# A change to a kernel

A Trainium2 kernel in raw Bass. Each change is traced through the code before it is run; then its result is given, and at the end why.

## The inputs

From the reference program:

~~~python
kernel_name = 'mk_cond_seq_d1_seqx_r4_0dc797'
_drawn_inputs = setup_inputs
def setup_inputs(seed: int=0):
    np.random.seed(seed)
    _w = jnp.asarray
    def _rec_inputs():
        import jax
        import jax.numpy as jnp
        _rk = jax.random.key(seed)
        x = 1.648e-05 + 1 * jax.random.normal(jax.random.fold_in(_rk, 1), (32, 64, 288), jnp.float32)
        _lenS = 64 - jax.random.randint(jax.random.fold_in(_rk, 7), (32,), 0, max(1, 64 // 4) + 1, jnp.int32)
        _lenS2 = 64 - jax.random.randint(jax.random.fold_in(_rk, 8), (32,), 0, max(1, 64 // 4) + 1, jnp.int32)
        cond_1152 = 0.00914911 + 1.00357 * jax.random.normal(jax.random.fold_in(_rk, 11), (32, 288), jnp.float32)
        return (x, cond_1152)
    x, cond_1152 = _rec_inputs()
    def _L0_cond_setup():
        import jax, jax.numpy as jnp
        import numpy as np
        NUM_HEADS = 16
        NUM_EXPERTS = 4
        TOP_K = 2
        LN_EPS = 1e-06
        def _ln(h):
            mu = jnp.mean(h, axis=-1, keepdims=True)
            var = jnp.var(h, axis=-1, keepdims=True)
            return (h - mu) * jax.lax.rsqrt(var + LN_EPS)
        def _modulate(h, shift, scale):
            return h * (1.0 + scale[:, None, :]) + shift[:, None, :]
        key = jax.random.key(seed)
        ks = jax.random.split(key, 12)
        B, N, C = (8, 256, 288)
        H = 4 * C
        E = NUM_EXPERTS
        s = 0.02
        return {'x': jax.random.normal(ks[0], (B, N, C), jnp.float32), 'c': jax.random.normal(ks[1], (B, C), jnp.float32), 'w_adaln': jax.random.normal(ks[2], (C, 6 * C), jnp.float32) * s, 'b_adaln': jnp.zeros((6 * C,), jnp.float32), 'w_qkv': jax.random.normal(ks[3], (C, 3 * C), jnp.float32) * s, 'b_qkv': jnp.zeros((3 * C,), jnp.float32), 'w_proj': jax.random.normal(ks[4], (C, C), jnp.float32) * s, 'b_proj': jnp.zeros((C,), jnp.float32), 'w_gate': jax.random.normal(ks[5], (C, E), jnp.float32) * s, 'w1': jax.random.normal(ks[6], (E, C, H), jnp.float32) * s, 'b1': jnp.zeros((E, H), jnp.float32), 'w2': jax.random.normal(ks[7], (E, H, C), jnp.float32) * s, 'b2': jnp.zeros((E, C), jnp.float32)}
    _L0_cond_all = _L0_cond_setup()
    _L0_cond_in = {k: v for k, v in _L0_cond_all.items() if k in ('w_adaln', 'b_adaln', 'w_qkv', 'b_qkv', 'w_proj', 'b_proj', 'w_gate', 'w1', 'b1', 'w2', 'b2')}
    del _L0_cond_all
    return {'x': x, 'cond_1152': cond_1152, 'L0_cond_w_adaln': _L0_cond_in['w_adaln'], 'L0_cond_b_adaln': _L0_cond_in['b_adaln'], 'L0_cond_w_qkv': _L0_cond_in['w_qkv'], 'L0_cond_b_qkv': _L0_cond_in['b_qkv'], 'L0_cond_w_proj': _L0_cond_in['w_proj'], 'L0_cond_b_proj': _L0_cond_in['b_proj'], 'L0_cond_w_gate': _L0_cond_in['w_gate'], 'L0_cond_w1': _L0_cond_in['w1'], 'L0_cond_b1': _L0_cond_in['b1'], 'L0_cond_w2': _L0_cond_in['w2'], 'L0_cond_b2': _L0_cond_in['b2']}
def setup_inputs(seed=0):
    import zlib
    import numpy as np
    out = dict(_drawn_inputs(seed))
    spreads = {'L0_cond_b_adaln': (0.0, 0.425),
     'L0_cond_b_qkv': (0.0, 0.8),
     'L0_cond_b_proj': (0.0, 0.344),
     'L0_cond_b1': (0.0, 0.8),
     'L0_cond_b2': (0.0, 0.505)}
    factors = {'L0_cond_w_qkv': 7.832,
     'L0_cond_w_proj': 5.242,
     'L0_cond_w_gate': 2.843,
     'L0_cond_w1': 2.678}
    for name, (base, spread) in spreads.items():
        noise = np.random.default_rng([zlib.crc32(name.encode()), seed]).standard_normal(out[name].shape)
        drawn = base * np.exp(spread * noise) if base else spread * noise
        out[name] = jnp.asarray(drawn.astype(out[name].dtype))
    for name, factor in factors.items():
        out[name] = (out[name] * factor).astype(out[name].dtype)
    return out
~~~

## The kernel

This version passes the check below. Parts that the changes do not touch are left out, as marked.

~~~python
from contextlib import ExitStack
import concourse.bass as bass
from concourse import mybir
FP32 = mybir.dt.float32
FP32R = mybir.dt.float32r
I32 = mybir.dt.int32
BF16 = mybir.dt.bfloat16
ALU = mybir.AluOpType
ACT = mybir.ActivationFunctionType
AX = mybir.AxisListType
P = 128
PAIRS = [(0, 0), (0, 3), (3, 0), (1, 1), (1, 4), (4, 1), (2, 2)]
REST, LO = 2, 3
def adaln_moe_kernel(nc, x, cond, w_ada, b_ada, w_qkv, b_qkv, w_proj, b_proj, w_gate, w1, b1, w2, b2, out):
    B, N, C = x.shape
    E, _, H = w1.shape
    NH = 16
    HD = C // NH
    T = B * N
    NT = T // P
    TPC = 4
    NC = NT // TPC
    CT = TPC * P
    BPC = CT // N
    KF = C // P
    CR = C - KF * P
    KT = KF + 1
    REP = P // CR
    CX = KT * P
    HG = NH // 4
    HW = 32
    VW = HD + 1
    HJ = H // P
    SCALE = float(HD) ** -0.5
    EPS = 1e-6
    MODN = 6 * C // 4
    IT = 2
    IR = IT * P
    ITEMS = T // IR
    TOP = 2
    MOST = TOP * ITEMS + E - 1
# ... lines 42 to 47 stand in the diff
    x_v = x.rearrange("b n c -> (b n) c").rearrange("(i p) c -> p i c", p=P)
    out_v = out.rearrange("b n c -> (b n) c").rearrange("(i p) c -> p i c", p=P)
    SEQS = P // N
    mods_dram = nc.dram_tensor("mods_scratch", [B, 6 * C], FP32, kind="Internal").ap()
    rows_dram = nc.dram_tensor("rows_scratch", [E * REGION, XW], FP32, kind="Internal").ap()
    res_dram = nc.dram_tensor("results_scratch", [TOP * T + IR, C], FP32, kind="Internal").ap()
    res_v = res_dram[0:TOP * T, :].rearrange("(s i p) c -> p s i c", p=P, s=TOP)
    mods_v = mods_dram.rearrange("(i s) c -> s i c", s=SEQS)
    ctx = ExitStack()
    with ctx:
        def sb(name, shape, dt=FP32, scope=ctx):
            return scope.enter_context(nc.sbuf_tensor(name, shape, dt))
        def sem(name):
            return ctx.enter_context(nc.semaphore(name))
        ps = ctx.enter_context(nc.psum_tensor("ps", [P, 8, 512], FP32))
        x_sb = sb("x_sb", [P, NT, C])
        s_att = ExitStack()
# ... lines 65 to 76 stand in the diff
        tri = sb("tri", [P, E, E])
        before = sb("before", [P, P])
# ... lines 79 to 105 left out
        per_expert = sb("per_expert", [P, 3, E], I32)
        item_row = sb("item_row", [P, ALL_ITEMS], I32)
        sa = ExitStack()
        wqk = sb("wqk", [P, 5, 2 * NH, HW], FP32R, sa)
        wv = sb("wv", [P, 5, C], FP32R, sa)
        wp = sb("wp", [P, 5, C], FP32R, sa)
# ... lines 112 to 115 left out
        stats = sb("stats", [P, NT, 6], FP32, sa)
        mv = sb("mv", [P, NT, 2], FP32, sa)
        rstd = sb("rstd", [P, NT], FP32, sa)
# ... lines 119 to 121 left out
        mods1 = sb("mods1", [P, TPC, 2, C], FP32, sa)
        mods2 = sb("mods2", [P, TPC, 3, C], FP32, sa)
        y1 = sb("y1", [P, TPC, CX], FP32, sa)
# ... lines 125 to 127 left out
        va = sb("va", [P, TPC, NH, VW], FP32, sa)
        mpad = sb("mpad", [P, HG, P], FP32, sa)
        rden = sb("rden", [P, NH], FP32, sa)
# ... lines 131 to 151 stand in the diff
        hs = sb("hs", [P, 2, HJ, IR], FP32R)
        next_w = sb("next_w", [P, IT, 2 * E])
        item_w = sb("item_w", [P, IT])
        item_to = sb("item_to", [P, IT], I32)
# ... lines 156 to 171 stand in the diff
        wqk_ready, wv_ready, wp_ready, bqk_ready = map(sem, ("wqk_ready", "wv_ready", "wp_ready", "bqk_ready"))
        e_ready, s_ready, sT_done, sT_ready, mod_done, mod_ready = map(
            sem, ("e_ready", "s_ready", "sT_done", "sT_ready", "mod_done", "mod_ready"))
        var1_ready, rstd1_ready = sem("var1_ready"), sem("rstd1_ready")
        dve_chain, passed = sem("dve_chain"), sem("passed")
        y1_norm, y1_ready, t1_done, h1_hi, h1_ready = map(sem, ("y1_norm", "y1_ready", "t1_done", "h1_hi", "h1_ready"))
# ... lines 178 to 181 left out
        ot_done, ox_hi, ox_ready, pj_done, pj_read, x2_ready = map(
            sem, ("ot_done", "ox_hi", "ox_ready", "pj_done", "pj_read", "x2_ready"))
        var2_ready, rstd2_ready, y2_norm, y2_ready, t2_done, yT_ready = map(
            sem, ("var2_ready", "rstd2_ready", "y2_norm", "y2_ready", "t2_done", "yT_ready"))
# ... lines 186 to 193 stand in the diff
        block = ctx.enter_context(nc.Block())
        def upto(n):
            return n + 1
# ... lines 197 to 199 left out
        def wait_apart(eng, s, value):
            eng.wait_ge(s, value)
            eng.sem_inc(passed, 1)
# ... lines 203 to 208 left out
        SPLIT_LD = 16 * (REP + 1)
        def rep_last(ap, n):
            return ap[:, KF * P:C].unsqueeze(1).broadcast_to([ap.shape[0], n, CR])
# ... lines 212 to 237 left out
            assert n % 2 == 0 or not more
        def first_jobs():
# ... lines 240 to 283 stand in the diff
            spread(mods2, NC - 1, G_A, 3, ld_mods2)
            sp.wait_ge(mx_done, upto(NT))
            load_split(sp, w1_raw, w1[0], ld_w1)
# ... lines 287 to 304 left out
            def item(n):
                wait_apart(sp, t_done, upto(IT * n + IT))
                wait_apart(sp, next_kept, upto(n + 1))
# ... lines 308 to 343 stand in the diff
            pool.wait_ge(pool_chain, 1)
            nc.gpsimd.affine_select(out=ident[:], in_=ident[:], compare_op=ALU.not_equal, fill=1.0, base=0,
# ... lines 346 to 365 left out
            nc.gpsimd.iota(pad_rows[:, :, CX + E:XW].bitcast(I32), pattern=[[1, IT], [0, E]], base=TOP * T,
                           channel_multiplier=IT).then_inc(consts_ready, 1)
            nc.gpsimd.iota(token_i[:], pattern=[[P, NT]], base=0, channel_multiplier=1).then_inc(consts_ready, 1)
# ... lines 369 to 390 stand in the diff
                                        ALU.add).then_inc(pool_chain, 1)
                pool.wait_ge(pool_chain, links)
                nc.gpsimd.tensor_tensor(rstd2[:, t % 2:t % 2 + 1], rstd2[:, t % 2:t % 2 + 1], minus_half[:, 0:1],
# ... lines 394 to 398 left out
                nc.gpsimd.tensor_tensor(y2[:, t, C:CX].rearrange("p (r n) -> p r n", n=CR),
                                        rep_last(y, REP - 1), rep_last(mods2[:, t, 1, :], REP - 1),
                                        ALU.add).then_inc(pool_chain, 1)
# ... lines 402 to 413 stand in the diff
                    if t == TPC - 1:
                        send_rows(0, c)
# ... lines 416 to 418 left out
            def send_rows(h, c):
                wait_apart(pool, route_ready, upto(2 * c + h + 1))
                for i in (2 * h, 2 * h + 1):
                    for choice in range(TOP):
# ... lines 423 to 434 stand in the diff
            def item(n):
                wait_apart(pool, y_ready, upto(n + 1))
                for i in range(IT):
                    nc.gpsimd.indirect_dma_start(
                        res_dram, bass.IndirectOffsetOnAxis(ap=item_to[:, i:i + 1], axis=0), y_out[:, i, :],
# ... lines 440 to 450 stand in the diff
            for qk in range(2):
                for i in range(4):
                    act.dma_start(bqk[HW * i:HW * i + HD, qk, :],
                                  b_qkv[qk * C:(qk + 1) * C].rearrange("(g i d) -> i d g", i=4, d=HD)[i],
                                  allow_slow_non_contiguous=True).then_inc(ld_bqk, 16)
            act.dma_start(wg[:, 0:KF, :], w_gate[0:KF * P, :].rearrange("(k p) n -> p k n", p=P)).then_inc(ld_small, 16)
# ... lines 457 to 467 stand in the diff
                return copy(dst, ps[:, bank, 0:KT * P].rearrange("p (k t) -> p k t", t=P))
            def job(name, c, bank):
                kind, i = name
                if kind == "T1":
                    act.wait_ge(t1_done, upto(TPC * c + i + 1))
                    hi_of_tile(h1[:, 0:KT, P * i:P * (i + 1)], bank).then_inc(h1_hi, 1)
# ... lines 474 to 479 stand in the diff
                    if qk:
                        act.wait_ge(kblk_ready, upto(HG * c))
                        nc.scalar.activation(kTb[:, g, :], ps[:, bank, :], ACT.Identity, bias=bias,
                                             scale=1.0).then_inc(kTb_ready, 1)
                        nc.scalar.activation(kT[:, g, :], ps[:, bank, :], ACT.Identity, bias=bias,
                                             scale=1.0).then_inc(qk_read, 1)
# ... lines 486 to 516 left out
            with act.Fori(0, NC - 1) as c:
# ... lines 518 to 526 stand in the diff
                nc.scalar.activation(w2s[q][:, 0], w2_raw[:], ACT.Copy).then_inc(w2hi, 1)
            def prepare(n):
                for i in range(IT):
                    wait_apart(act, t_done, upto(IT * n + i + 1))
                    copy(xT[:, 0:KT, P * i:P * (i + 1)],
                         ps[:, 6 + i, 0:KT * P].rearrange("p (k t) -> p k t", t=P)).then_inc(xT_hi, 1)
            def expert(e, q):
                def item(n):
# ... lines 535 to 554 stand in the diff
                expert(2 * e + 1, 1)
        @block.vector
        def _(dve):
            V = nc.vector
            chain = [0, 0]
            def link(ins, base=0):
                chain[0] += 1
                ins.then_inc(dve_chain, 1)
                dve.wait_ge(dve_chain, base + chain[0])
            def split_weight(dst, raw, s):
                for k in range(KT):
                    last = V.tensor_copy(dst(k), raw(k))
                link(last)
                for k in range(KF):
                    V.tensor_tensor(dst(LO + k), raw(k), dst(k), ALU.subtract)
                for r in (1, 3):
                    rr = slice(CR * r, CR * (r + 1))
                    last = V.tensor_tensor(dst(REST)[rr], raw(KF)[rr], dst(REST)[rr], ALU.subtract)
                last.then_inc(s, 1)
            V.memset(sT[CR:CR + 1, KF, :], 1.0).then_inc(ident_ready, 1)
            dve.wait_ge(e_ready, 1)
# ... lines 576 to 611 stand in the diff
            link(V.tensor_copy(count[:], i_first[:, :, 0]))
# ... lines 613 to 758 left out
                        waiting = None
# ... lines 760 to 770 stand in the diff
                chunk(c, True, LINKS * c)
                assert chain[0] - before == LINKS, chain[0] - before
# ... lines 773 to 786 left out
            V.tensor_copy(per_expert[:, 1], i_before[:])
            link(V.tensor_copy(per_expert[:, 2], count[:]))
# ... lines 789 to 804 stand in the diff
                    lo_of_tile(xT[:, :, P * i:P * (i + 1)],
                               ps[:, 6 + i, 0:KT * P].rearrange("p (k t) -> p k t", t=P)).then_inc(xT_ready, 1)
# ... lines 807 to 809 left out
            def expert(e, q):
                def item(n):
                    dve.wait_ge(s2_done, upto(IT * n))
                    for j in range(HJ):
                        dve.wait_ge(gelu_done, upto(HJ * n + j + 1))
                        V.tensor_copy(hs[:, 0, j, :], h32[:, j % 2, :]).then_inc(h_hi, 1)
                        dve.wait_ge(h_hi, upto(HJ * n + j + 1))
                        V.tensor_tensor(hs[:, 1, j, :], h32[:, j % 2, :], hs[:, 0, j, :],
                                        ALU.subtract).then_inc(h_ready, 1)
                    wait_apart(dve, results_sent, upto(n))
                    wait_apart(dve, next_kept, upto(n + 1))
                    V.tensor_copy(item_w[:], next_w[:, :, bass.ds(e, 1)].rearrange("p i a -> p (i a)"))
                    V.tensor_copy(item_to[:], next_w[:, :, bass.ds(E + e, 1)].rearrange(
                        "p i a -> p (i a)").bitcast(I32)).then_inc(w_kept, 1)
                    wait_apart(dve, w_kept, upto(n + 1))
                    keep_next(n + 1)
                    prepare(n + 1)
                    for i in range(IT):
                        dve.wait_ge(s2_done, upto(IT * n + i + 1))
                        V.tensor_tensor(y_add[:, i, :], ps[:, 4 + i, 0:C],
                                        b2_b[:, bass.ds(e, 1), :].rearrange("p a c -> p (a c)"), ALU.add
                                        ).then_inc(y_read, 1)
                    wait_apart(dve, y_read, upto(IT * n + IT))
# ... lines 833 to 859 stand in the diff
            def split_matmul(out_ap, stat, mov):
                for n, (a, b) in enumerate(PAIRS):
                    last = M(out_ap, stat(a), mov(b), start=(n == 0), stop=(n == len(PAIRS) - 1))
                return last
            pe.wait_ge(ident_ready, 2)
            pe.wait_ge(s_ready, 1)
            for k in range(KT):
                n = P if k < KF else CR
                last = nc.tensor.transpose(ps[0:n, 0, B * k:B * (k + 1)], c_sb[:, 2, P * k:P * k + n], ident[0:B, 0:B])
            last.then_inc(sT_done, 1)
            pe.wait_ge(sT_ready, 1)
# ... lines 871 to 885 stand in the diff
                return last
# ... lines 887 to 892 left out
            def job(name, c, bank):
# ... lines 894 to 900 stand in the diff
                        pe.wait_ge(h1_ready, upto(TPC * c + TPC))
                    g, first_head = i % HG, (NH if i < HG else 0)
# ... lines 903 to 993 left out
            start_counts(pe, t1_done, qk_done, v_done, mx_done, mt_done, st_done, pv_done, ot_done, pj_done,
# ... lines 995 to 1006 stand in the diff
            def prepare(n):
                wait_apart(pe, ld_rows, 16 * n + 16)
                pe.wait_ge(xT_ready, upto(IT * n))
                for i in range(IT):
                    transpose_tile(xr[:, i, :], 6 + i).then_inc(t_done, 1)
            def expert(e, q):
# ... lines 1013 to 1020 stand in the diff
                    for i in range(IT):
                        rows = slice(P * i, P * (i + 1))
                        for j in range(HJ):
                            if i == 0:
                                pe.wait_ge(h_ready, upto(HJ * n + j + 1))
                            for k, (a, b) in enumerate(((0, 0), (0, 1), (1, 0))):
                                last = M(ps[:, 4 + i, 0:C], hs[:, a, j, rows], w2s[q][:, b, j, :],
# ... lines 1028 to 1033 stand in the diff
            prepare(0)
            with pe.Fori(0, E // 2) as e:
# ... lines 1036 to 1039 left out
def kernel(**inputs):
# ... lines 1041 to 1046 left out
    for name in _INS:
        a = _np.ascontiguousarray(inputs[name])
        arrays[f"in_{name}_dram"] = a
        args.append(nc.dram_tensor(f"in_{name}_dram", a.shape, _mybir.dt.from_np(a.dtype), kind="ExternalInput").ap())
# ... lines 1051 to 1054 left out
~~~

## The check

Each version is built for the chip and then run in the instruction-level simulator with its race detector on. The run must end, and the outputs must be finite and agree with the reference within bounds. A version can fail by a data race, a semaphore race, a deadlock, NaN or inf, wrong values, a read of memory that it has not written, or a refusal by the build. The simulator fills memory that was never written with NaN and refuses most reads of bytes that still belong to an earlier tile.

## Change 1, to the kernel above

~~~diff
--- before.py
+++ after.py
@@ -42,6 +42,8 @@
     ALL_ITEMS = MOST + ITEMS + 1
     REGION = T + 2 * IR
     XW = CX + 2 * E
+    FT = 2
+    SLOTS = 4
     FAR = 2.0 ** 15
     assert E * REGION < FAR
     SH_A, SC_A, G_A, SH_M, SC_M, G_M = (k * C for k in range(6))
@@ -65,12 +67,25 @@
         kblk = sb("kblk", [P, HG, BPC, 4, N], BF16, s_att)
         pT = sb("pT", [P, 4, HG, N], FP32, s_att)
         s_att.close()
+        s_low = ExitStack()
+        res_low = sb("res_low", [P, NT, C], FP32, s_low)
+        s_low.close()
         w1_raw = sb("w1_raw", [P, KT, H])
         w2_raw = sb("w2_raw", [P, HJ, C])
         stage_flat = w1_raw[:].rearrange("p k h -> p (k h)")
         assert 4 * C <= H
         wqkv_raw = stage_flat[:, 0:3 * C * KT].rearrange("p (k n) -> p k n", k=KT)
         wp_raw = stage_flat[:, 3 * C * KT:4 * C * KT].rearrange("p (k n) -> p k n", k=KT)
+        s0 = ExitStack()
+        w_ada_sb = sb("w_ada_sb", [P, KT, 6 * C], FP32, s0)
+        s0.close()
+        w1s = [sb("w1s_0", [P, 5, HJ, P], FP32R)]
+        s_qk = ExitStack()
+        qT = sb("qT", [P, HG, CT], FP32, s_qk)
+        kT = sb("kT", [P, HG, CT], FP32, s_qk)
+        qTb = sb("qTb", [P, HG, CT], BF16, s_qk)
+        s_qk.close()
+        w2s = [sb("w2s_0", [P, 2, HJ, C], FP32R)]
         ident = sb("ident", [P, P])
         b1_sb = sb("b1_sb", [P, E, HJ])
         minus_half = sb("minus_half", [P, NT])
@@ -131,21 +146,15 @@
         o_sb = sb("o_sb", [P, 2, CX], FP32, sa)
         ox = sb("ox", [P, 2, 5, P], FP32R, sa)
         pj = sb("pj", [P, 2, C], FP32, sa)
-        s0 = ExitStack()
-        w_ada_sb = sb("w_ada_sb", [P, KT, 6 * C], FP32, s0)
         assert 9 * C + KT * B <= TPC * 3 * C
         mods2_flat = mods2[:].rearrange("p i k c -> p (i k c)")
         mod_sb = mods2_flat[0:B, 0:6 * C]
         c_sb = mods2_flat[0:B, 6 * C:9 * C].rearrange("b (k c) -> b k c", c=C)
         sT = mods2_flat[:, 9 * C:9 * C + KT * B].rearrange("p (k b) -> p k b", b=B)
-        s0.close()
-        qT = sb("qT", [P, HG, CT], FP32, sa)
-        kT = sb("kT", [P, HG, CT], FP32, sa)
-        qTb = sb("qTb", [P, HG, CT], BF16, sa)
         kTb = sb("kTb", [P, HG, CT], BF16, sa)
         sa.close()
-        w1s = [sb(f"w1s_{q}", [P, 5, HJ, P], FP32R) for q in range(2)]
-        w2s = [sb(f"w2s_{q}", [P, 2, HJ, C], FP32R) for q in range(2)]
+        w1s.append(sb("w1s_1", [P, 5, HJ, P], FP32R))
+        w2s.append(sb("w2s_1", [P, 2, HJ, C], FP32R))
         xr = sb("xr", [P, IT, XW])
         xT = sb("xT", [P, 5, IR], FP32R)
         h32 = sb("h32", [P, 2, IR])
@@ -156,16 +165,17 @@
         y_add = sb("y_add", [P, IT, C])
         y_out = sb("y_out", [P, IT, C])
         b2_b = sb("b2_b", [P, E, C])
-        gm = sb("gm", [P, 2, TPC, C])
-        res = sb("res", [P, 2, TOP, TPC, C])
+        gm = sb("gm", [P, NT, C])
+        res = sb("res", [P, SLOTS, FT, C])
         ld_c, ld_ada, ld_x, ld_qkv, ld_wp = map(sem, ("ld_c", "ld_ada", "ld_x", "ld_qkv", "ld_wp"))
         ld_bqk, ld_small, ld_b1, ld_w1, ld_w2 = map(sem, ("ld_bqk", "ld_small", "ld_b1", "ld_w1", "ld_w2"))
         ld_mods1, ld_mods2, ld_b2, mods_out, stored = map(
             sem, ("ld_mods1", "ld_mods2", "ld_b2", "mods_out", "stored"))
         ld_rows, pads_out, scattered = sem("ld_rows"), sem("pads_out"), sem("scattered")
         rows_out, rows_sent, results_sent = sem("rows_out"), sem("rows_sent"), sem("results_sent")
-        ld_res = [sem("ld_res0"), sem("ld_res1")]
-        ld_gm = [sem("ld_gm0"), sem("ld_gm1")]
+        ld_res = [sem(f"ld_res{k}") for k in range(SLOTS)]
+        ld_low, low_gated, low_added = sem("ld_low"), sem("low_gated"), sem("low_added")
+        ld_gm, ld_x0 = sem("ld_gm"), sem("ld_x0")
         router_chain = sem("router_chain")
         pool_chain, ident_ready, bias_set, consts_ready, pads_ready = map(
             sem, ("pool_chain", "ident_ready", "bias_set", "consts_ready", "pads_ready"))
@@ -186,8 +196,8 @@
         lg_done, lg_ready, rmax_ready, rexp_ready, sel_ready, rt_done, rt_read, route_ready, items_ready = map(
             sem, ("lg_done", "lg_ready", "rmax_ready", "rexp_ready", "sel_ready", "rt_done", "rt_read",
                   "route_ready", "items_ready"))
-        w1hi, w1_ready, w2hi, w2_ready, t_done, xT_hi, xT_ready, next_kept = map(
-            sem, ("w1hi", "w1_ready", "w2hi", "w2_ready", "t_done", "xT_hi", "xT_ready", "next_kept"))
+        w1hi, w1_ready, w1_rest, w2hi, w2_ready, t_done, xT_hi, xT_ready, next_kept = map(
+            sem, ("w1hi", "w1_ready", "w1_rest", "w2hi", "w2_ready", "t_done", "xT_hi", "xT_ready", "next_kept"))
         h_hi, w_kept = sem("h_hi"), sem("w_kept")
         s1_done, gelu_done, h_ready, s2_done, y_read, y_ready, res_ready = map(
             sem, ("s1_done", "gelu_done", "h_ready", "s2_done", "y_read", "y_ready", "res_ready"))
@@ -240,44 +250,49 @@
             jobs = [("T1", i) for i in range(4)] + [("QK", i) for i in range(8)] + [("V", 0)]
             return [(j, 0, 3 - n % 2) for n, j in enumerate(jobs)]
         ROWS_OUT = 16 * TOP * TPC
-        def over_items(eng, e, item, between=None):
+        def unit_slot(j):
+            half = j // 4 % 2
+            return ps[:, j % 4, IR * half:IR * (half + 1)]
+        def over_items(eng, e, item, *between):
             eng.wait_ge(items_ready, 1)
             items = eng.value_load(per_expert[0:1, 0, bass.ds(e, 1)], min_val=0, max_val=ITEMS)
             first = eng.value_load(per_expert[0:1, 1, bass.ds(e, 1)], min_val=0, max_val=MOST)
-            start = 0
-            if between is not None:
-                start = 2
-                for k in range(start):
-                    with eng.If(items > k):
-                        item(first + k)
-                    between(k, first)
-            with eng.Fori(start, ITEMS) as k:
+            for k, work in enumerate(between):
+                with eng.If(items > k):
+                    item(first + k)
+                work(first)
+            with eng.Fori(len(between), ITEMS) as k:
                 with eng.If(k < items):
                     item(first + k)
         @block.sync
         def _(sp):
             sp.dma_start(c_sb[:, 0, :], cond).then_inc(ld_c, 16)
+            sp.dma_start(x_sb[:, 0:TPC, :], x_v[:, 0:TPC, :]).then_inc(ld_x0, 16)
             sp.dma_start(w_ada_sb[:, 0:KF, :],
                          w_ada[0:KF * P, :].rearrange("(k p) n -> p k n", p=P)).then_inc(ld_ada, 16)
             sp.dma_start(w_ada_sb[0:CR, KF, :], rows_rep(w_ada)).then_inc(ld_ada, 16)
             sp.dma_start(w_ada_sb[CR:CR + 1, KF, :], b_ada.unsqueeze(0)).then_inc(ld_ada, 16)
-            for c in range(NC):
+            for c in range(1, NC):
                 sp.dma_start(x_sb[:, TPC * c:TPC * (c + 1), :],
                              x_v[:, TPC * c:TPC * (c + 1), :]).then_inc(ld_x, 16)
-            sp.wait_ge(mod_ready, 1)
-            sp.dma_start(mods_dram, mod_sb).then_inc(mods_out, 16)
-            sp.wait_ge(mods_out, 16)
+            def send_modulation(half):
+                sp.wait_ge(mod_ready, half + 1)
+                cols = slice(2 * MODN * half, 2 * MODN * (half + 1))
+                sp.dma_start(mods_dram[:, cols], mod_sb[:, cols]).then_inc(mods_out, 16)
+                sp.wait_ge(mods_out, 16 * (half + 1))
             def spread(dst, c, first, n, s):
                 for q in range(SEQS):
                     sp.dma_start(dst[N * q:N * (q + 1)],
                                  mods_v[q, bass.ds(TPC * c, TPC), first:first + n * C].rearrange(
                                      "i (k c) -> i k c", c=C).partition_broadcast(N)).then_inc(s, 16)
+            send_modulation(0)
             spread(mods1, 0, SH_A, 2, ld_mods1)
+            send_modulation(1)
             with sp.Fori(0, NC - 1) as c:
                 sp.wait_ge(x2_ready, upto(TPC * c))
                 sp.wait_ge(y2_ready, upto(TPC * c))
                 spread(mods2, c, G_A, 3, ld_mods2)
-                sp.wait_ge(y1_ready, upto(c + 1))
+                sp.wait_ge(y1_ready, upto(TPC * c + TPC))
                 spread(mods1, c + 1, SH_A, 2, ld_mods1)
             sp.wait_ge(y2_ready, upto(NT - TPC))
             sp.wait_ge(x2_ready, upto(NT - TPC))
@@ -308,36 +323,40 @@
                 load_rows(n + 1)
             def load_next(e):
                 sp.wait_ge(w1_ready, upto(e + 1))
+                sp.wait_ge(w1_rest, upto(2 * e + 2))
                 load_split(sp, w1_raw, w1[bass.ds(e + 1, 1), :, :].rearrange("a c h -> (a c) h"), ld_w1)
                 sp.wait_ge(w2_ready, upto(e + 1))
                 sp.dma_start(w2_raw[:, :, :],
                              w2[bass.ds(e + 1, 1), :, :].rearrange("a (p j) c -> (a p) j c", j=HJ)).then_inc(ld_w2, 16)
             load_next(0)
             with sp.Fori(0, E - 2) as e:
-                over_items(sp, e, item, lambda k, first: load_next(e + 1) if k == 1 else None)
-            with sp.Fori(E - 2, E) as e:
-                over_items(sp, e, item)
+                over_items(sp, e, item, lambda first: None, lambda first: None, lambda first: load_next(e + 1))
+            over_items(sp, E - 2, item)
+            sp.wait_ge(w1_ready, upto(E))
+            sp.wait_ge(w1_rest, upto(2 * E))
+            sp.wait_ge(w2_ready, upto(E))
+            before_last = sp.value_load(per_expert[0:1, 1, E - 1:E], min_val=0, max_val=MOST)
+            wait_apart(sp, results_sent, upto(before_last))
             for c in range(NC):
-                if c == 0:
-                    items = sp.value_load(per_expert[0:1, 0, E - 1:E], min_val=0, max_val=ITEMS)
-                    first = sp.value_load(per_expert[0:1, 1, E - 1:E], min_val=0, max_val=MOST)
-                    sp.wait_ge(results_sent, upto(items + first))
-                if c >= 2:
-                    sp.wait_ge(res_ready, c - 1)
-                for choice in range(TOP):
-                    sp.dma_start(res[:, c % 2, choice],
-                                 res_v[:, choice, TPC * c:TPC * (c + 1), :]).then_inc(ld_res[c % 2], 16)
+                tiles = slice(TPC * c, TPC * (c + 1))
+                sp.dma_start(res_low[:, tiles], res_v[:, 0, tiles, :]).then_inc(ld_low, 16)
                 for q in range(SEQS):
-                    sp.dma_start(gm[N * q:N * (q + 1), c % 2, :, :],
-                                 mods_v[q, TPC * c:TPC * (c + 1), G_M:G_M + C].partition_broadcast(N)
-                                 ).then_inc(ld_gm[c % 2], 16)
-                if c >= 1:
-                    sp.wait_ge(res_ready, c)
-                    sp.dma_start(out_v[:, TPC * (c - 1):TPC * c, :],
-                                 x_sb[:, TPC * (c - 1):TPC * c, :]).then_inc(stored, 16)
-            sp.wait_ge(res_ready, NC)
-            sp.dma_start(out_v[:, TPC * (NC - 1):NT, :], x_sb[:, TPC * (NC - 1):NT, :]).then_inc(stored, 16)
-            sp.wait_ge(stored, 16 * NC)
+                    sp.dma_start(gm[N * q:N * (q + 1), tiles, :],
+                                 mods_v[q, tiles, G_M:G_M + C].partition_broadcast(N)).then_inc(ld_gm, 16)
+            over_items(sp, E - 1, item)
+            items = sp.value_load(per_expert[0:1, 0, E - 1:E], min_val=0, max_val=ITEMS)
+            sp.wait_ge(results_sent, upto(items + before_last))
+            def load_results(k):
+                sp.dma_start(res[:, k % SLOTS], res_v[:, 1, FT * k:FT * (k + 1), :]).then_inc(ld_res[k % SLOTS], 16)
+            for k in range(SLOTS):
+                load_results(k)
+            for k in range(NT // FT):
+                sp.wait_ge(res_ready, k + 1)
+                sp.dma_start(out_v[:, FT * k:FT * (k + 1), :],
+                             x_sb[:, FT * k:FT * (k + 1), :]).then_inc(stored, 16)
+                if k + SLOTS < NT // FT:
+                    load_results(k + SLOTS)
+            sp.wait_ge(stored, 16 * (NT // FT))
         @block.gpsimd
         def _(pool):
             nc.gpsimd.memset(ident[:], 0.0).then_inc(pool_chain, 1)
@@ -369,22 +388,24 @@
             nc.gpsimd.iota(first_i[:], pattern=[[REGION, E], [IR, ITEMS]], base=0,
                            channel_multiplier=0).then_inc(consts_ready, 1)
             nc.gpsimd.iota(number_i[:], pattern=[[1, ALL_ITEMS]], base=0, channel_multiplier=0).then_inc(consts_ready, 1)
-            pool.wait_ge(var1_ready, 1)
-            nc.gpsimd.tensor_scalar(rstd[:], mv[:, :, 1], EPS, None, ALU.add).then_inc(pool_chain, 1)
-            pool.wait_ge(pool_chain, 4)
-            nc.gpsimd.tensor_tensor(rstd[:], rstd[:], minus_half[:], ALU.pow).then_inc(rstd1_ready, 1)
-            def modulate1(c):
+            def rstd1(tiles, n, links):
+                pool.wait_ge(var1_ready, n)
+                nc.gpsimd.tensor_scalar(rstd[:, tiles], mv[:, tiles, 1], EPS, None, ALU.add).then_inc(pool_chain, 1)
+                pool.wait_ge(pool_chain, links)
+                nc.gpsimd.tensor_tensor(rstd[:, tiles], rstd[:, tiles], minus_half[:, tiles],
+                                        ALU.pow).then_inc(rstd1_ready, 1)
+            def modulate1(c, links):
                 pool.wait_ge(ld_mods1, 16 * SEQS * c + 16 * SEQS)
-                pool.wait_ge(y1_norm, upto(TPC * c + TPC))
-                nc.gpsimd.tensor_tensor(y1[:, :, 0:C], y1[:, :, 0:C], mods1[:, :, 1, :], ALU.mult).then_inc(pool_chain, 1)
-            def modulate1_shift(c, links):
-                pool.wait_ge(pool_chain, links)
-                nc.gpsimd.tensor_tensor(y1[:, :, C:CX].rearrange("p i (r n) -> p i r n", n=CR),
-                                        y1[:, :, KF * P:C].unsqueeze(2).broadcast_to([P, TPC, REP - 1, CR]),
-                                        mods1[:, :, 0, KF * P:C].unsqueeze(2).broadcast_to([P, TPC, REP - 1, CR]),
-                                        ALU.add).then_inc(pool_chain, 1)
-                pool.wait_ge(pool_chain, links + 1)
-                nc.gpsimd.tensor_tensor(y1[:, :, 0:C], y1[:, :, 0:C], mods1[:, :, 0, :], ALU.add).then_inc(y1_ready, 1)
+                for i in range(TPC):
+                    y = y1[:, i, 0:C]
+                    pool.wait_ge(y1_norm, upto(TPC * c + i + 1))
+                    nc.gpsimd.tensor_tensor(y, y, mods1[:, i, 1, :], ALU.mult).then_inc(pool_chain, 1)
+                    pool.wait_ge(pool_chain, links + 2 * i + 1)
+                    nc.gpsimd.tensor_tensor(y1[:, i, C:CX].rearrange("p (r n) -> p r n", n=CR),
+                                            rep_last(y, REP - 1), rep_last(mods1[:, i, 0, :], REP - 1),
+                                            ALU.add).then_inc(pool_chain, 1)
+                    pool.wait_ge(pool_chain, links + 2 * i + 2)
+                    nc.gpsimd.tensor_tensor(y, y, mods1[:, i, 0, :], ALU.add).then_inc(y1_ready, 1)
             def tile_norm(t, c, links):
                 wait_apart(pool, var2_ready, upto(TPC * c + t + 1))
                 nc.gpsimd.tensor_scalar(rstd2[:, t % 2:t % 2 + 1], mv2[:, t % 2, 1:2], EPS, None,
@@ -402,12 +423,11 @@
                 pool.wait_ge(pool_chain, links + 2)
                 nc.gpsimd.tensor_tensor(y, y, mods2[:, t, 1, :], ALU.add).then_inc(y2_ready, 1)
             def chunk(c, more):
-                links = 6 + LINKS * c
+                links = BEFORE + LINKS * c
                 pool.wait_ge(ld_mods2, 16 * SEQS * c + 16 * SEQS)
                 if more:
-                    modulate1(c + 1)
-                    modulate1_shift(c + 1, links + 1)
-                    links += 2
+                    modulate1(c + 1, links)
+                    links += 2 * TPC
                 for t in range(TPC):
                     tile_norm(t, c, links + 1)
                     links += 3
@@ -423,12 +443,14 @@
                         nc.gpsimd.indirect_dma_start(
                             rows_dram, bass.IndirectOffsetOnAxis(ap=places[:, choice, i, 0:1], axis=0), y2[:, i, :],
                             None).then_inc(rows_out, 16)
-            LINKS = 2 + 3 * TPC
-            modulate1(0)
-            modulate1_shift(0, 5)
+            LINKS = 5 * TPC
+            BEFORE = 5 + 2 * TPC
+            rstd1(slice(0, TPC), 1, 4)
+            modulate1(0, 4)
             for weight_split in (wqk_ready, wv_ready, wp_ready):
                 pool.wait_ge(weight_split, 1)
             nc.gpsimd.memset(kblk[:], 0.0).then_inc(kblk_zero, 1)
+            rstd1(slice(TPC, NT), 2, BEFORE)
             with pool.Fori(0, NC - 1) as c:
                 chunk(c, True)
             chunk(NC - 1, False)
@@ -440,11 +462,38 @@
                         None).then_inc(scattered, 16)
                 wait_apart(pool, scattered, 16 * IT * n + 16 * IT)
                 pool.sem_inc(results_sent, 1)
-            with pool.Fori(0, E) as e:
-                over_items(pool, e, item)
+            w1_in = w1_raw[:].rearrange("p k (q j) -> p k j q", j=HJ)
+            def expert(e, q):
+                def rest_lo(first):
+                    wait_apart(pool, w1hi, upto(KT * e + 2 * KT))
+                    for r in (1, 3):
+                        rr = slice(CR * r, CR * (r + 1))
+                        nc.gpsimd.tensor_tensor(w1s[1 - q][rr, REST], w1_in[rr, KF], w1s[1 - q][rr, REST],
+                                                ALU.subtract).then_inc(w1_rest, 1)
+                    wait_apart(pool, w1_rest, upto(2 * e + 4))
+                def w2_lo(first):
+                    wait_apart(pool, w2hi, upto(e + 2))
+                    nc.gpsimd.tensor_tensor(w2s[1 - q][:, 1], w2_raw[:], w2s[1 - q][:, 0],
+                                            ALU.subtract).then_inc(w2_ready, 1)
+                over_items(pool, e, item, lambda first: None, rest_lo, w2_lo)
+            def add_low(c):
+                if c == 0:
+                    pool.wait_ge(ld_low, 16 * NC)
+                    pool.wait_ge(ld_gm, 16 * SEQS * NC)
+                tiles = slice(TPC * c, TPC * (c + 1))
+                nc.gpsimd.tensor_tensor(res_low[:, tiles], res_low[:, tiles], gm[:, tiles], ALU.mult).then_inc(low_gated, 1)
+                pool.wait_ge(low_gated, c + 1)
+                nc.gpsimd.tensor_tensor(x_sb[:, tiles], x_sb[:, tiles], res_low[:, tiles], ALU.add).then_inc(low_added, 1)
+            with pool.Fori(0, E // 2 - 1) as e:
+                expert(2 * e, 0)
+                expert(2 * e + 1, 1)
+            expert(E - 2, 0)
+            over_items(pool, E - 1, item, *[lambda first, c=c: add_low(c) for c in range(NC)])
         @block.scalar
         def _(act):
             load_split(act, wqkv_raw, w_qkv, ld_qkv)
+            act.wait_ge(ld_c, 16)
+            nc.scalar.activation(c_sb[:, 1, :], c_sb[:, 0, :], ACT.Exp, scale=-1.0).then_inc(e_ready, 1)
             act.dma_start(bv_b[:], b_qkv[2 * C:3 * C].partition_broadcast(P)).then_inc(ld_small, 16)
             act.dma_start(bp_b[:], b_proj.partition_broadcast(P)).then_inc(ld_small, 16)
             act.wait_ge(bias_set, 2)
@@ -457,11 +506,6 @@
             act.dma_start(wg[0:CR, KF, :], rows_rep(w_gate)).then_inc(ld_small, 16)
             load_split(act, wp_raw, w_proj, ld_wp)
             act.dma_start(b1_sb[:], b1.rearrange("e (p j) -> p e j", j=HJ)).then_inc(ld_b1, 16)
-            act.wait_ge(ld_c, 16)
-            nc.scalar.activation(c_sb[:, 1, :], c_sb[:, 0, :], ACT.Exp, scale=-1.0).then_inc(e_ready, 1)
-            act.wait_ge(bqk_ready, 1)
-            act.wait_ge(mod_ready, 1)
-            act.wait_ge(mods_out, 16)
             def copy(dst, src):
                 return nc.scalar.activation(dst, src, ACT.Copy)
             def hi_of_tile(dst, bank):
@@ -474,6 +518,7 @@
                 elif kind == "QK":
                     qk, g = (1, i) if i < HG else (0, i - HG)
                     if i == 0:
+                        act.wait_ge(bqk_ready, 1)
                         act.wait_ge(st_done, upto(TPC * c))
                     act.wait_ge(qk_done, upto(2 * HG * c + i + 1))
                     bias = bqk[:, qk, g:g + 1]
@@ -518,9 +563,9 @@
                 chunk(c, True)
             chunk(NC - 1, False)
             w1_in = w1_raw[:].rearrange("p k (q j) -> p k j q", j=HJ)
-            def w1_hi(e, q):
+            def w1_hi(e, q, slots):
                 wait_apart(act, ld_w1, SPLIT_LD * e + SPLIT_LD)
-                for k in range(KT):
+                for k in slots:
                     nc.scalar.activation(w1s[q][:, k], w1_in[:, k], ACT.Copy).then_inc(w1hi, 1)
             def w2_hi(e, q):
                 wait_apart(act, ld_w2, 16 * e + 16)
@@ -535,20 +580,24 @@
                     for j in range(HJ):
                         act.wait_ge(s1_done, upto(HJ * n + j + 1))
                         wait_apart(act, h_ready, upto(HJ * n + max(j - 1, 0)))
-                        nc.scalar.activation(h32[:, j % 2, :], ps[:, j % 4, 0:IR], ACT.Gelu_apprx_tanh,
+                        nc.scalar.activation(h32[:, j % 2, :], unit_slot(j), ACT.Gelu_apprx_tanh,
                                              bias=b1_sb[:, bass.ds(e, 1), j:j + 1].rearrange("p a b -> p (a b)"),
                                              ).then_inc(gelu_done, 1)
                     prepare(n + 1)
-                def split_next(k, first):
+                def next_w1(first, slots):
                     with act.If(e < E - 1):
                         wait_apart(act, s2_done, upto(IT * first))
-                        (w1_hi, w2_hi)[k](e + 1, 1 - q)
-                over_items(act, e, item, split_next)
+                        w1_hi(e + 1, 1 - q, slots)
+                def next_w2(first):
+                    with act.If(e < E - 1):
+                        w2_hi(e + 1, 1 - q)
+                over_items(act, e, item, lambda first: next_w1(first, (0, 1)), lambda first: next_w1(first, (REST,)),
+                           next_w2)
             act.wait_ge(ld_b1, 16)
+            w1_hi(0, 0, (0, 1, REST))
+            w2_hi(0, 0)
             act.wait_ge(items_ready, 1)
             act.wait_ge(rows_sent, upto(NC))
-            w1_hi(0, 0)
-            w2_hi(0, 0)
             prepare(0)
             with act.Fori(0, E // 2) as e:
                 expert(2 * e, 0)
@@ -576,36 +625,45 @@
             link(V.tensor_scalar(c_sb[:, 1, :], c_sb[:, 1, :], 1.0, None, ALU.add))
             link(V.reciprocal(c_sb[:, 2, :], c_sb[:, 1, :]))
             V.tensor_tensor(c_sb[:, 2, :], c_sb[:, 2, :], c_sb[:, 0, :], ALU.mult).then_inc(s_ready, 1)
+            dve.wait_ge(sT_done, 1)
+            V.tensor_copy(sT[:, 0:KF, :], ps[:, 0, 0:KF * B].rearrange("p (k b) -> p k b", b=B))
+            V.tensor_copy(sT[0:CR, KF, :], ps[0:CR, 0, KF * B:KT * B]).then_inc(sT_ready, 1)
+            def stats1(tiles):
+                for t in tiles:
+                    last = V.bn_stats(stats[:, t, :], x_sb[:, t, :])
+                link(last)
+                for t in tiles:
+                    last = V.bn_aggr(mv[:, t, :], stats[:, t, :])
+                last.then_inc(var1_ready, 1)
+            def modulation(half):
+                dve.wait_ge(mod_done, half + 1)
+                cols = slice(2 * MODN * half, 2 * MODN * (half + 1))
+                link(V.tensor_copy(mod_sb[:, cols].rearrange("b (g n) -> b g n", n=MODN),
+                                   ps[0:B, 4 + 2 * half:6 + 2 * half, 0:MODN]))
+                scale = mod_sb[:, (SC_A, SC_M)[half]:(SC_A, SC_M)[half] + C]
+                V.tensor_scalar(scale, scale, 1.0, None, ALU.add).then_inc(mod_ready, 1)
+            dve.wait_ge(ld_x0, 16)
+            stats1(range(TPC))
             dve.wait_ge(ld_qkv, SPLIT_LD)
             dve.wait_ge(pads_ready, 2)
             qk_raw = wqkv_raw[:, :, 0:2 * C].rearrange("p k (h d) -> p k h d", d=HD)
             split_weight(lambda s: wqk[:, s, :, 0:HD], lambda k: qk_raw[:, k], wqk_ready)
-            dve.wait_ge(sT_done, 1)
-            V.tensor_copy(sT[:, 0:KF, :], ps[:, 0, 0:KF * B].rearrange("p (k b) -> p k b", b=B))
-            V.tensor_copy(sT[0:CR, KF, :], ps[0:CR, 0, KF * B:KT * B]).then_inc(sT_ready, 1)
+            modulation(0)
             split_weight(lambda s: wv[:, s, :], lambda k: wqkv_raw[:, k, 2 * C:3 * C], wv_ready)
-            dve.wait_ge(mod_done, 1)
-            link(V.tensor_copy(mod_sb.rearrange("b (g n) -> b g n", n=MODN), ps[0:B, 1:5, 0:MODN]))
-            V.tensor_scalar(mod_sb[:, SC_A:SC_A + C], mod_sb[:, SC_A:SC_A + C], 1.0, None, ALU.add)
-            V.tensor_scalar(mod_sb[:, SC_M:SC_M + C], mod_sb[:, SC_M:SC_M + C], 1.0, None,
-                            ALU.add).then_inc(mod_ready, 1)
-            dve.wait_ge(ld_x, 16 * NC)
-            for t in range(NT):
-                last = V.bn_stats(stats[:, t, :], x_sb[:, t, :])
-            link(last)
-            for t in range(NT):
-                last = V.bn_aggr(mv[:, t, :], stats[:, t, :])
-            last.then_inc(var1_ready, 1)
             dve.wait_ge(ld_bqk, 8 * 16)
             V.tensor_scalar(bqk[:, 0, :], bqk[:, 0, :], SCALE, None, ALU.mult).then_inc(bqk_ready, 1)
-            dve.wait_ge(ld_wp, SPLIT_LD)
-            split_weight(lambda s: wp[:, s, :], lambda k: wp_raw[:, k, :], wp_ready)
+            def rest_of_start():
+                dve.wait_ge(ld_wp, SPLIT_LD)
+                split_weight(lambda s: wp[:, s, :], lambda k: wp_raw[:, k, :], wp_ready)
+                modulation(1)
+                dve.wait_ge(ld_x, 16 * (NC - 1))
+                stats1(range(TPC, NT))
+                dve.wait_ge(ld_small, 4 * 16)
+            dve.wait_ge(consts_ready, 9)
             dve.wait_ge(rstd1_ready, 1)
-            dve.wait_ge(consts_ready, 9)
-            dve.wait_ge(ld_small, 4 * 16)
             start_counts(dve, kblk_ready, y1_norm, h1_ready, v_ready, red_done, add_done, o_ready, ox_ready, pj_read,
                          x2_ready, var2_ready, y2_norm, lg_ready, rmax_ready, sel_ready, rt_read, route_ready,
-                         h_ready, xT_ready, next_kept, y_read, y_ready, w1_ready, w2_ready)
+                         h_ready, xT_ready, next_kept, y_read, y_ready, w1_ready, w1_rest, w2_ready)
             V.tensor_copy(token[:], token_i[:])
             V.tensor_copy(i_number[:], number_i[:])
             link(V.tensor_copy(i_first[:], first_i[:]))
@@ -760,11 +818,13 @@
             norm1(0)
             for name, c, bank in first_jobs():
                 if name == ("QK", 0):
+                    rest_of_start()
                     dve.wait_ge(kblk_zero, 1)
                 if not (name[0] == "QK" and name[1] >= HG):
                     job(name, c, bank, 0)
             neg_max(0, 0)
             add_max(0, 0)
+            dve.wait_ge(rstd1_ready, 2)
             LINKS = 4 * TPC + 2 * 8
             before = chain[0]
             with dve.Fori(0, NC - 1) as c:
@@ -789,16 +849,10 @@
             dve.sem_inc(items_ready, 1)
             w1_in = w1_raw[:].rearrange("p k (q j) -> p k j q", j=HJ)
             def w1_lo(e, q):
-                dve.wait_ge(w1hi, upto(KT * e + KT))
+                dve.wait_ge(w1hi, upto(KT * e + KF))
                 for k in range(KF):
-                    V.tensor_tensor(w1s[q][:, LO + k], w1_in[:, k], w1s[q][:, k], ALU.subtract)
-                for r in (1, 3):
-                    rr = slice(CR * r, CR * (r + 1))
-                    last = V.tensor_tensor(w1s[q][rr, REST], w1_in[rr, KF], w1s[q][rr, REST], ALU.subtract)
+                    last = V.tensor_tensor(w1s[q][:, LO + k], w1_in[:, k], w1s[q][:, k], ALU.subtract)
                 last.then_inc(w1_ready, 1)
-            def w2_lo(e, q):
-                dve.wait_ge(w2hi, upto(e + 1))
-                V.tensor_tensor(w2s[q][:, 1], w2_raw[:], w2s[q][:, 0], ALU.subtract).then_inc(w2_ready, 1)
             def prepare(n):
                 for i in range(IT):
                     dve.wait_ge(xT_hi, upto(IT * n + i + 1))
@@ -833,27 +887,31 @@
                     for i in range(IT):
                         ins = V.tensor_scalar(y_out[:, i, :], y_add[:, i, :], item_w[:, i:i + 1], None, ALU.mult)
                     ins.then_inc(y_ready, 1)
-                def split_next(k, first):
+                def next_w1(first):
                     with dve.If(e < E - 1):
-                        (w1_lo, w2_lo)[k](e + 1, 1 - q)
-                over_items(dve, e, item, split_next)
+                        w1_lo(e + 1, 1 - q)
+                over_items(dve, e, item, next_w1)
             start_counts(dve, h_hi, w_kept)
+            w1_lo(0, 0)
+            dve.wait_ge(w1hi, upto(KT))
+            for r in (1, 3):
+                rr = slice(CR * r, CR * (r + 1))
+                V.tensor_tensor(w1s[0][rr, REST], w1_in[rr, KF], w1s[0][rr, REST], ALU.subtract).then_inc(w1_rest, 1)
+            dve.wait_ge(w2hi, upto(1))
+            V.tensor_tensor(w2s[0][:, 1], w2_raw[:], w2s[0][:, 0], ALU.subtract).then_inc(w2_ready, 1)
             dve.wait_ge(rows_sent, upto(NC))
-            w1_lo(0, 0)
-            w2_lo(0, 0)
             keep_next(0)
             prepare(0)
             dve.wait_ge(ld_b2, 16 * E)
             with dve.Fori(0, E // 2) as e:
                 expert(2 * e, 0)
                 expert(2 * e + 1, 1)
-            for c in range(NC):
-                tiles = slice(TPC * c, TPC * (c + 1))
-                dve.wait_ge(ld_res[c % 2], 16 * TOP * (c // 2 + 1))
-                dve.wait_ge(ld_gm[c % 2], 16 * SEQS * (c // 2 + 1))
-                link(V.tensor_tensor(res[:, c % 2, 0], res[:, c % 2, 0], res[:, c % 2, 1], ALU.add))
-                link(V.tensor_tensor(gm[:, c % 2], gm[:, c % 2], res[:, c % 2, 0], ALU.mult))
-                V.tensor_tensor(x_sb[:, tiles, :], x_sb[:, tiles, :], gm[:, c % 2], ALU.add).then_inc(res_ready, 1)
+            dve.wait_ge(low_added, NC)
+            for k in range(NT // FT):
+                tiles = slice(FT * k, FT * (k + 1))
+                dve.wait_ge(ld_res[k % SLOTS], 16 * (k // SLOTS + 1))
+                link(V.tensor_tensor(res[:, k % SLOTS], res[:, k % SLOTS], gm[:, tiles], ALU.mult))
+                V.tensor_tensor(x_sb[:, tiles, :], x_sb[:, tiles, :], res[:, k % SLOTS], ALU.add).then_inc(res_ready, 1)
         @block.tensor
         def _(pe):
             M = nc.tensor.matmul
@@ -871,15 +929,12 @@
             pe.wait_ge(ld_ada, 3 * 16)
             for g in range(4):
                 cols = slice(MODN * g, MODN * (g + 1))
-                o = ps[0:B, 1 + g, 0:MODN]
+                o = ps[0:B, 4 + g, 0:MODN]
                 for k in range(KT):
                     n = P if k < KF else CR + 1
                     last = M(o, sT[0:n, k, :], w_ada_sb[0:n, k, cols], start=(k == 0), stop=(k == KF))
-            last.then_inc(mod_done, 1)
-            pe.wait_ge(wqk_ready, 1)
-            pe.wait_ge(wv_ready, 1)
-            pe.wait_ge(wp_ready, 1)
-            pe.wait_ge(ld_small, 4 * 16)
+                if g % 2 == 1:
+                    last.then_inc(mod_done, 1)
             def transpose_tile(rows, bank):
                 for k in range(KT):
                     last = nc.tensor.transpose(ps[:, bank, P * k:P * (k + 1)], rows[:, P * k:P * (k + 1)], ident[:])
@@ -894,7 +949,7 @@
                 kind, i = name
                 n = upto(TPC * c + i + 1)
                 if kind == "T1":
-                    pe.wait_ge(y1_ready, upto(c + 1))
+                    pe.wait_ge(y1_ready, n)
                     transpose_tile(y1[:, i, :], bank).then_inc(t1_done, 1)
                 elif kind == "QK":
                     if i == 0:
@@ -995,12 +1050,18 @@
                          t2_done, lg_done, rt_done, t_done, s1_done, s2_done)
             done = []
             for name, c, bank in first_jobs():
+                if name == ("QK", 0):
+                    pe.wait_ge(wqk_ready, 1)
+                if name == ("V", 0):
+                    pe.wait_ge(wv_ready, 1)
                 done.append((name, c))
                 if len(done) > 2:
                     wait_read(*done[-3])
                 job(name, c, bank)
             max_scores(0, 0)
             move_max(0, 0)
+            pe.wait_ge(wp_ready, 1)
+            pe.wait_ge(ld_small, 4 * 16)
             with pe.Fori(0, NC - 1) as c:
                 chunk(c, True)
             chunk(NC - 1, False)
@@ -1013,8 +1074,8 @@
                 def item(n):
                     pe.wait_ge(xT_ready, upto(IT * n + IT))
                     for j in range(HJ):
-                        pe.wait_ge(gelu_done, upto(HJ * n + max(j - 3, 0)))
-                        split_matmul(ps[:, j % 4, 0:IR], lambda a: w1s[q][:, a, j, :],
+                        pe.wait_ge(gelu_done, upto(HJ * n + max(j - 7, 0)))
+                        split_matmul(unit_slot(j), lambda a: w1s[q][:, a, j, :],
                                      lambda b: xT[:, b, :]).then_inc(s1_done, 1)
                     prepare(n + 1)
                     pe.wait_ge(y_read, upto(IT * n))
@@ -1028,6 +1089,7 @@
                                          start=(j == 0 and k == 0), stop=(j == HJ - 1 and k == 2))
                         last.then_inc(s2_done, 1)
                 pe.wait_ge(w1_ready, upto(e + 1))
+                pe.wait_ge(w1_rest, upto(2 * e + 2))
                 pe.wait_ge(w2_ready, upto(e + 1))
                 over_items(pe, e, item)
             pe.wait_ge(items_ready, 1)
~~~

### Trace

1. The diff in order.
 - Constants: `FT = 2`, `SLOTS = 4`.
 - Layout: `res_low` under `w1_raw`/`w2_raw`; `w_ada_sb` under `w1s_0`; `qT`, `kT`, `qTb` under `w2s_0`; `gm` and `res` reshaped.
 - Semaphores: four `ld_res`, single `ld_gm`, and `ld_x0`, `ld_low`, `low_gated`, `low_added`, `w1_rest`.
 - `unit_slot` (half banks of PSUM 0-3) and `over_items(*between)`.
 - SP: modulation in halves, `load_next` after the third item, early low results, ring of four for the rest.
 - Pool: `rstd1` twice, `modulate1` per tile, `rest_lo`, `w2_lo`, `add_low`.
 - ACT: earlier exp, three waits removed, w1 split in two parts, `unit_slot` read.
 - DVE: `stats1`, `modulation(half)`, `rest_of_start`, shorter `w1_lo`, new tail.
 - PE: modulation into banks 4-7, waits moved, `max(j - 7, 0)`.

2. Sizes: T=2048, NT=16, NC=4, KT=3, HJ=9, IR=256, E=4, SEQS=2. `res_low` is 16·288·4 = 18432 B over `w1_raw` (13824) plus `w2_raw` (10368). `w_ada_sb` 20736 B fits inside `w1s_0` (23040), and `qT+kT+qTb` = 20480 B inside `w2s_0` (20736). The later area loses 43776 B of `w1s_0`/`w2s_0`, which is now permanent; `gm+res` is 27648 B before and after. No evident growth, so no space refusal is indicated.

3. Can early `w1_hi(0,0)`/`w2_hi(0,0)` overwrite live bytes? `w_ada_sb` is read only by the modulation matmuls, long finished. `kT` and `qT` feed PE work of the last chunk, and ACT runs `w2_hi` after its own `chunk(NC - 1, False)`, whose body is partly left out; its evacuation waits would follow the last score matmuls. Removing ACT's `mod_ready` wait is consistent, since `kT` no longer lies on `w_ada_sb`. `b2_b` moves down into bytes of the `sa` scope; its load lies in left-out lines, so nothing is concluded from it.

4. Modulation: MODN=432, so each half is 864 = 3C columns. Half 0 holds SH_A, SC_A, G_A; half 1 holds SH_M, SC_M, G_M. DVE copies banks 4-5 after `mod_done` 1 while PE may write 6-7: different banks. SP waits `mods_out` 16 before `mods1` and 32 before `mods2` overwrites `mod_sb`. This closes.

5. Pool counts: the first `rstd1` reaches 4. `modulate1(0, 4)` waits 5, 6, then 7, 8, up to 12. The second `rstd1` makes 13, and BEFORE = 5+8 = 13. Per chunk 8 + 12 = 20 = LINKS. `y1_ready` now rises four times a chunk; PE waits `n` per tile and SP waits `upto(TPC * c + TPC)`. Closed.

6. Start-up deadlock? Pool's `kblk` memset needs `wp_ready`, which DVE gives in `rest_of_start` before job ("QK", 0). DVE gets there through T1 jobs needing only `modulate1(0)`, which Pool issues earlier. Pool then runs `rstd1` for tiles 4-15, and DVE waits `rstd1_ready` 2 only before its loop. No cycle.

7. Weights: `w1_rest` starts at 1, DVE makes it 3, and Pool adds two for each of three experts, reaching 9 = `upto(2 * E)`. Pool's additions come after ACT's split of a load that SP issued only past `w1_rest` 3, so the two writers are ordered. `load_next(e+1)` at SP's third gap needs Pool's `w2_lo` after the same third item; rows for the fourth were already requested. No cycle. `w1_raw` reuse is held by `w1_ready` and `w1_rest` together. Pool's subtractions use SBUF operands only, so they do not meet the no-PSUM rule.

8. Tail: SP waits `w1_ready` 5, `w1_rest` 9, `w2_ready` 5 before `res_low` lands. `results_sent` through `before_last` covers experts 0-2. Choice 0 must name the lower expert; those routing lines are left out. Pool waits `ld_low` 64 and `ld_gm` 128, the full totals. DVE waits `low_added` 4 before touching `x_sb`. Each `res` slot is reloaded after `res_ready` k+1, with one DMA per slot in flight. Closed on the printed lines.

9. Now the unit banks. `unit_slot` gives `ps[:, j % 4, IR * half:...]`: j=0 is bank 0 columns 0-255, j=4 is bank 0 columns 256-511, j=8 is bank 0 columns 0-255. At j=8 PE waits `upto(HJ * n + 1)`, so unit 0 has been read; bytes are never reused early. A `start` on unit 4 clears the bank's written bits, but unit 0 is already a complete sum, so its value survives.

10. Is PE's write of unit 4 ordered against ACT's read of unit 0? PE waits `gelu_done, upto(HJ * n + max(j - 7, 0))`; for j=4 that is `upto(HJ * n)`, the previous item's total. ACT reads unit 0 after `s1_done` `upto(HJ * n + 1)`. That wait orders PE unit 0 before ACT, not ACT before PE unit 4. The other PE waits before j=4, `xT_ready` and the weight waits, do not depend on this item's gelu. The old `max(j - 3, 0)` gave `upto(HJ * n + 1)` at j=4, exactly the missing edge. The pairs (1,5), (2,6), (3,7) are open in the same way, and at j=8 unit 4's read in bank 0 is open.

11. Do different columns save it? The Trainium skill's PSUM page states that a TensorE write and a ScalarE read of one bank and quadrant collide even at disjoint columns, and that the hardware does not arbitrate; it asks for guarding by bank. Both accesses cover all 128 partitions, so no quadrant separates them.

12. Can they meet in time? After item `first`, ACT runs `next_w1(first, (0, 1))`: two copies of 1152 elements each, perhaps waiting for `ld_w1`. PE meanwhile may start the next item, whose xT was prepared, and run up to eight units. Seven matmuls of 256 columns make a unit, so PE can be near unit 4 when ACT begins unit 0. The later `REST` and w2 splits open the same window.

13. Weighing: the counts, the weight hand-over and the tail close on the printed lines. The unordered bank sharing of PE and ACT is met in the first expert's items and has no closing line. What remains uncertain is whether disjoint halves of a bank are reported on the schedule that runs. The forecast is a PSUM bank conflict, counted as a data race.

Verdict before the run: it fails with a data race (chance of passing: 42 in 100).

### Result

The version failed with a data race.

~~~text
PsumBankConflict: PSUM bank conflict (core 0): PE WRITE(ps) and the earlier Activation READ(ps) both use PSUM bank 0, partitions 0-31, and nothing orders them: the earlier instruction is Activation instruction #167 and engine PE is only synchronized with Activation instructions through #166.
Prior Instruction I-1807 : ACT Activation out=[dt.float32@h32_set:[[512, 128], [1, 256]]] in=[dt.float32@ps_set:[[4096, 128], [1, 256]], dt.float32@b1_sb_set:R[Activation_tmp_1805][[36, 128], [1, 1]], 1, 0] func=ActivationFunctionType.Gelu_apprx_tanh  update:S[gelu_done]++1
Current Instruction I-5814 :  PE Matmult wait:S[gelu_done]>=R[PE_tmp_5779] out=[dt.float32@ps_set+256:[[4096, 128], [1, 256]]] in=[dt.float32r@xT_set:[[1280, 128], [1, 256]], dt.float32r@w1s_0_set+512:[[5760, 128], [1, 128]]] start_tensor_calc=True stop_tensor_calc=False tile_size=(128, 128) tile_position=(0, 0) 
~~~

## Trying a fix

Step 10 found this fault: the PE write at `ps_set+256` is unit 4 in bank 0, and the unordered Activation #167 is the gelu read there, one past #166. The repair must supply `upto(HJ * n + j - 3)` for every unit from 4 to 8.

~~~diff
--- before.py
+++ after.py
@@ -1075,5 +1075,5 @@
                     pe.wait_ge(xT_ready, upto(IT * n + IT))
                     for j in range(HJ):
-                        pe.wait_ge(gelu_done, upto(HJ * n + max(j - 7, 0)))
+                        pe.wait_ge(gelu_done, upto(HJ * n + max(j - 3, 0)))
                         split_matmul(unit_slot(j), lambda a: w1s[q][:, a, j, :],
                                      lambda b: xT[:, b, :]).then_inc(s1_done, 1)
~~~

Units j and j - 4 share bank j % 4, and the wait now counts the read of unit j - 4. Unit 8 waits for unit 4; a new item's units wait for all reads of the item before. No count changes, and no cycle appears, because no gelu needs a later unit. The remaining risk is a hidden fault, mainly the early read of the choice 0 results beside the last expert's scatters, which rests on left-out routing lines. Chance of passing: 70 in 100.

The patched version passed the check.

The run confirms that the old bound, taken alone, orders the bank's reads and writes, though nothing was run on a chip. The patch cures the fault. It gives up the deeper run-ahead of PE: each bank again holds one pending unit, so the halves in `unit_slot` bring no extra room. The forecast's doubt about early choice 0 results guessed at left-out lines; the check reported nothing there.

## Why change 1 failed

The deciding rule comes from the Trainium skill's PSUM page: accesses of two engines to one bank and quadrant must be ordered, even at disjoint columns. Before the change, each unit took the first half of bank j % 4, and `max(j - 3, 0)` made PE wait for the read of the unit that had used that bank four units earlier.

A chip could be harmed: on overlap the page gives `PSUM_COLLISION` and mostly wrong reads. Not run.

The trace in hindsight. The trace's forecast was right, and step 10 decided it. Its further pairs, and unit 4 against j=8, are likewise unordered; the failing run stopped before showing them, and the patched version's wait covers them all.

Step 3's "`b2_b` moves down" is false by the printed allocation order: 43776 B leave after `sa`'s start, which itself rises 43776 B, so the sum is unchanged; it is lower only relative to `sa`. Step 6's "needing only `modulate1(0)`" overstates: T1 also passes PE's `t1_done` and ACT's `h1_hi`. Step 1's "three waits removed" on ACT is two removed and one, `bqk_ready`, moved to the QK job. Step 2's "No evident growth" passes over the end of `sa`, which rises 23296 B (43776 less the 20480 of `qT`, `kT` and `qTb`); the build accepted it.

Steps 3, 6 and 8 lean on left-out lines. The failing run settles step 13's doubt whether disjoint halves are reported; step 12's timing window stays unconfirmed.

To carry over. When a change packs two matmul outputs into halves of one PSUM bank, recount the waits per bank and quadrant: each write by one engine and each read by another there must be ordered, one way or the other, even where their columns differ. It is enough that the later of the two waits for the earlier, as PE does in the patch.
